# A change to a kernel

A Trainium2 kernel in raw Bass for eight cores. Each change is traced through the code before it is run; then its result is given, and at the end why.

## The inputs

From the reference program:

~~~python
kernel_name = 'mk_seq_preln_d1_jaxref_1024_1d2050'
def setup_inputs(seed: int = 0):
    np.random.seed(seed)
    _w = jnp.asarray
    def _L0_attn_setup():
        import jax, jax.numpy as jnp
        import numpy as np
        import math
        from functools import partial
        N_HEAD = 16
        CHUNK = 64
        key = jax.random.key(seed)
        ks = jax.random.split(key, 5)
        B, T, D = (4, 4096, 1024)
        s = 0.02
        return {'x': jax.random.normal(ks[0], (B, T, D), jnp.float32), 'Wq': jax.random.normal(ks[1], (D, D), jnp.float32) * s, 'Wk': jax.random.normal(ks[2], (D, D), jnp.float32) * s, 'Wv': jax.random.normal(ks[3], (D, D), jnp.float32) * s, 'Wo': jax.random.normal(ks[4], (D, D), jnp.float32) * s, 'alpha_raw': jnp.zeros((1, N_HEAD, 1, 1), jnp.float32), 'beta_raw': jnp.zeros((1, N_HEAD, 1, 1), jnp.float32)}
    _L0_attn_in = _L0_attn_setup()
    def _L0_ffn_setup():
        import jax, jax.numpy as jnp
        import numpy as np
        DM, NE, ES, ESZ = (1024, 16, 4, 64)
        BATCH, SEQ = (8, 2048)
        key = jax.random.key(seed)
        k = jax.random.split(key, 5)
        scale = 0.02
        return {'x': jax.random.normal(k[0], (BATCH, SEQ, DM), dtype=jnp.float32), 'controller': jax.random.normal(k[1], (DM, NE, ES), dtype=jnp.float32) * scale, 'f1': jax.random.normal(k[2], (DM, NE, ES, ESZ), dtype=jnp.float32) * scale, 'f2': jax.random.normal(k[3], (NE, ES, ESZ, DM), dtype=jnp.float32) * scale, 'bias': jax.random.normal(k[4], (NE, ES, ESZ), dtype=jnp.float32) * scale}
    _L0_ffn_in = _L0_ffn_setup()
    _d = {
        "L0_attn_x": _L0_attn_in["x"],
        "L0_attn_Wq": _L0_attn_in["Wq"],
        "L0_attn_Wk": _L0_attn_in["Wk"],
        "L0_attn_Wv": _L0_attn_in["Wv"],
        "L0_attn_Wo": _L0_attn_in["Wo"],
        "L0_attn_alpha_raw": _L0_attn_in["alpha_raw"],
        "L0_attn_beta_raw": _L0_attn_in["beta_raw"],
        "L0_ffn_controller": _L0_ffn_in["controller"],
        "L0_ffn_f1": _L0_ffn_in["f1"],
        "L0_ffn_f2": _L0_ffn_in["f2"],
        "L0_ffn_bias": _L0_ffn_in["bias"],
    }
    _x0 = _d["L0_attn_x"]
    _d["L0_attn_x"] = jax.random.normal(jax.random.fold_in(jax.random.key(seed), 1), (16, 2048, 1024), dtype=_x0.dtype)
    del _x0
    return _d
~~~

## The kernel

This version passes the check below. Parts that the changes do not touch are left out, as marked.

~~~python
import numpy as np
from contextlib import ExitStack
import concourse.bass as bass
import concourse.mybir as mybir
from concourse.bass_utils import run_bass_kernel_spmd
F32 = mybir.dt.float32
BF16 = mybir.dt.bfloat16
AF = mybir.ActivationFunctionType
ALU = mybir.AluOpType
AX = mybir.AxisListType.X
NCORE = 8
TC = 4096
D = 1024
NH = 16
NT = 32
NCONST = 16 * 14
PREP = 13
NY = 8
NR = 12
NPRE = 4
class Signal:
    def __init__(self, sem):
        self.sem = sem
        self.n = 0
    def on(self, ins, by=1):
        ins.then_inc(self.sem, by)
        self.n += by
        return self.n
def hrow(h):
    return (h % 2) * 8 + h // 2
def build_nc():
    nc = bass.Bass("TRN2", target_bir_lowering=False)
    ap = {}
    def din(name, shape):
        ap[name] = nc.dram_tensor(name, shape, F32, kind="ExternalInput").ap()
        return ap[name]
# ... lines 37 to 53 left out
    out_h = nc.dram_tensor("out", [TC, D], F32, kind="ExternalOutput").ap()
    x1_d = nc.dram_tensor("x1d", [TC, D], BF16, kind="Internal").ap()
    f1_d = nc.dram_tensor("f1d", [4096, D], BF16, kind="Internal").ap()
    f2_d = nc.dram_tensor("f2d", [4096, D], BF16, kind="Internal").ap()
    with ExitStack() as ctx:
        def sb(stack, name, shape, dt=BF16):
            return stack.enter_context(nc.sbuf_tensor(name, shape, dt))
        def ps(stack, name, shape, dt=F32):
            return stack.enter_context(nc.psum_tensor(name, shape, dt))
        def sem(name):
            return ctx.enter_context(nc.semaphore(name))
# ... lines 65 to 83 left out
def choice_load(y, env, n):
    y.dma_start(out=env["y_sb"][n % NY], in_=env["x1_d"][n * 128:n * 128 + 128, :]).then_inc(env["s_yx"][n % NY], 16)
def choice_stats(v, env, n):
    y, stat, bst = env["y_sb"][n % NY], env["s_ystat"], env["bst_y"]
    v.wait_ge(env["s_yx"][n % NY], 16 * (n // NY + 1))
    if n > 0:
        v.wait_ge(stat, 3 * n)
    if n > 1:
        v.wait_ge(env["s_yln"], 2 * n - 2)
    v.bn_stats(bst[:, 0:6], y[:, 0:512]).then_inc(stat, 1)
    v.bn_stats(bst[:, 6:12], y[:, 512:1024]).then_inc(stat, 1)
    v.wait_ge(stat, 3 * n + 2)
    v.bn_aggr(env["mv_y"][n % 2][:, 0:2], bst[:, 0:12]).then_inc(stat, 1)
def choice_ln(s, env, n):
    rstd, s_ln = env["rstd_y"][n % 2], env["s_yln"]
    s.wait_ge(env["s_ystat"], 3 * n + 3)
    if n > 1:
        s.wait_ge(env["s_y"], n - 1)
    s.activation(rstd[:, 0:1], env["mv_y"][n % 2][:, 1:2], AF.Ln, bias=env["cst"][:, 0:1]).then_inc(s_ln, 1)
    s.wait_ge(s_ln, 2 * n + 1)
    s.activation(rstd[:, 1:2], rstd[:, 0:1], AF.Exp, scale=-0.5).then_inc(s_ln, 1)
def choice_norm(v, env, n):
    y = env["y_sb"][n % NY]
    v.wait_ge(env["s_yln"], 2 * n + 2)
    v.tensor_scalar(y, y, env["mv_y"][n % 2][:, 0:1], env["rstd_y"][n % 2][:, 1:2],
                    ALU.subtract, ALU.mult).then_inc(env["s_y"], 1)
def phase_a(nc, ctx, sb, ps, sem, env):
    x_h, x1_d = env["x_h"], env["x1_d"]
# ... lines 112 to 136 left out
    s_q = sem("s_q")
    s_sq = sem("s_sq")
    s_kss = sem("s_kss")
    s_kmax = sem("s_kmax")
    s_rk = sem("s_rk")
    s_ktm = sem("s_ktm")
    s_tk = sem("s_tk")
    s_kfm = sem("s_kfm")
    s_ka = sem("s_ka")
    s_pg = sem("s_pg")
    s_g = sem("s_g")
    s_mask = sem("s_mask")
    s_pa = sem("s_pa")
    s_a = sem("s_a")
    s_ai = sem("s_ai")
    s_pb = sem("s_pb")
    s_b = sem("s_b")
    s_pw = sem("s_pw")
    s_w = sem("s_w")
    s_ph = sem("s_ph")
# ... lines 157 to 162 left out
    s_exp = sem("s_exp")
    s_ptm = sem("s_ptm")
    s_pden = sem("s_pden")
    s_lden = sem("s_lden")
# ... lines 167 to 170 left out
    s_o = sem("s_o")
    s_pwo = sem("s_pwo")
    s_x1 = sem("s_x1")
    with ExitStack() as pa:
# ... lines 175 to 178 left out
        mlo = sb(pa, "mlo", [128, 64])
        mup = sb(pa, "mup", [128, 64])
# ... lines 181 to 191 left out
        xn_fm = [sb(pa, f"xnf{b}", [128, 1024]) for b in range(2)]
        kaq_fm = [sb(pa, f"kaq{b}", [128, 2048]) for b in range(3)]
        kraw = sb(pa, "kraw", [128, 1024], F32)
        sq_sb = sb(pa, "sq_sb", [128, 1024], F32)
        kss = sb(pa, "kss", [128, 16], F32)
        rk = sb(pa, "rk", [128, 16], F32)
        k_tm = [sb(pa, f"kt{b}", [128, 1024]) for b in range(3)]
        k_fm = [sb(pa, f"kf{b}", [128, 1024]) for b in range(3)]
        v_tm = [sb(pa, f"vt{b}", [128, 1024]) for b in range(3)]
        g_sb = sb(pa, "g_sb", [128, 1024])
        A = [sb(pa, f"A{k}", [128, 1024]) for k in range(5)]
        AI5 = sb(pa, "AI5", [128, 1024])
        B = [sb(pa, f"B{k}", [128, 1024]) for k in range(5)]
        W = [sb(pa, f"W{k}", [128, 1024]) for k in range(2)]
        Wf = sb(pa, "Wf", [128, 1024])
        RHS = sb(pa, "RHS", [128, 1024])
        H_sb = sb(pa, "H_sb", [128, 1024])
        M_sb = sb(pa, "M_sb", [128, 1024])
        Ms_sb = sb(pa, "Ms_sb", [128, 1024])
        PT = [sb(pa, f"PT{b}", [128, 1024]) for b in range(2)]
        rden = sb(pa, "rden", [128, 1024], F32)
        Pn = sb(pa, "Pn", [128, 1024])
        o_fm = sb(pa, "o_fm", [128, 1024])
        x1_sb = [sb(pa, f"x1b{b}", [128, 1024]) for b in range(2)]
        psD0 = ps(pa, "psD0", [128, 512])
        psD1 = ps(pa, "psD1", [128, 512])
        psXY = ps(pa, "psXY", [128, 2048])
        psWW = ps(pa, "psW", [128, 1024])
        psX, psY, psW = psXY[:, 0:1024], psXY[:, 1024:2048], psWW[:, :]
        psT = psD0[:, :].bitcast(BF16)
        gram_scores = psXY[:, :].rearrange("p (h b c) -> p h b c", b=2, c=64)
        ka_fm = [kaq[:, 0:1024] for kaq in kaq_fm]
        q_fm = [kaq[:, 1024:2048] for kaq in kaq_fm]
        def heads(ap):
            return ap.rearrange("p (h c) -> p h c", c=64)
        def by_mask(m):
            return m[:, :].unsqueeze(1).broadcast_to([128, 16, 64])
        def home(h, s, k):
            return s if h % 2 == 0 or k % 2 == 0 else 1 - s
        def xbuf(t):
            return x_sb[(t + 3) % 7]
        def sync(y):
            def load_x(t, part):
                row = part // 2 * 2048 + t * 64 + part % 2 * 32
                y.dma_start(out=xbuf(t)[part * 32:part * 32 + 32, :], in_=x_h[row:row + 32, :]).then_inc(s_x[t % 7], 16)
            def store_x1(t, hf):
                y.wait_ge(s_x1, 2 * t + hf + 1)
                y.dma_start(out=x1_d[t * 128:t * 128 + 128, hf * 512:hf * 512 + 512],
                            in_=x1_sb[t % 2][:, hf * 512:hf * 512 + 512]).then_inc(s_x1st[t % 2], 16)
# ... lines 241 to 245 left out
            for i in range(0, NT + 3):
                if i + 3 < NT:
                    y.wait_ge(s_v, 2 * i + 1)
                    if i > 3:
                        y.wait_ge(s_x1, 2 * (i - 3))
                    load_x(i + 3, 0)
                    y.wait_ge(s_v, 2 * i + 2)
                    load_x(i + 3, 1)
                    y.wait_ge(s_q, 2 * i + 1)
                    load_x(i + 3, 2)
                    y.wait_ge(s_q, 2 * i + 2)
                    load_x(i + 3, 3)
                if i == NT:
                    y.wait_ge(s_x1, 2 * 28)
                    y.wait_ge(s_x1st[0], 32 * 3)
                    y.wait_ge(s_x1st[1], 32 * 3)
# ... lines 262 to 268 left out
        def pool(g):
# ... lines 270 to 289 left out
            def cast(u, part):
                if not 0 <= u < NT:
                    return
                w_h, w_d = (f1_h, f1_d) if part < 4 else (f2_h, f2_d)
                r, c = u * 128 + part % 4 // 2 * 64, part % 2 * 512
                g.dma_start(out=w_d[r:r + 64, c:c + 512], in_=w_h[r:r + 64, c:c + 512]).then_inc(s_cast, 16)
            for i in range(0, NT + 3):
                u, e, j = i - 2, i - 3, i - 1
                if 0 <= u < NT:
                    g.wait_ge(s_exp, u + 1)
                    g.tensor_tensor(heads(PT[u % 2][:, :]), heads(PT[u % 2][:, :]), by_mask(mj), ALU.mult).then_inc(s_ptm, 1)
                cast(u, 0)
                if 0 <= j < NT:
                    g.wait_ge(s_kfm, j + 1)
                    g.tensor_tensor(ka_fm[j % 3].rearrange("p (a t) -> p a t", a=8),
                                    k_fm[j % 3][:, :].rearrange("p (a t) -> p a t", a=8),
                                    nega[:, :].unsqueeze(2).broadcast_to([128, 8, 128]), ALU.mult).then_inc(s_ka, 1)
                if i < NT:
                    g.wait_ge(s_kraw, 2 * i + 2)
                    g.tensor_tensor(sq_sb[:], kraw[:], kraw[:], ALU.mult).then_inc(s_sq, 1)
                cast(u, 1)
                cast(u, 2)
                if 0 <= e < NT - 1:
                    g.wait_ge(s_m, e + 1)
                    g.tensor_tensor(Ms_sb[:, :].rearrange("p (s a c) -> p s a c", s=2, a=8),
                                    M_sb[:, :].rearrange("p (s a c) -> p s a c", s=2, a=8),
                                    b01[:, :].unsqueeze(1).unsqueeze(3).broadcast_to([128, 2, 8, 64]),
                                    ALU.mult).then_inc(s_ms, 1)
                cast(u, 3)
                if i < NT:
                    g.wait_ge(s_rk, 2 * i + 2)
                    g.tensor_tensor(heads(k_tm[i % 3][:, :]), heads(kraw[:, :]),
                                    rk[:, :].unsqueeze(2).broadcast_to([128, 16, 64]), ALU.mult).then_inc(s_ktm, 1)
                cast(u, 4)
                if 0 <= u < NT:
                    g.wait_ge(s_rec, u + 1)
                    if u > 0:
                        g.wait_ge(s_po, u)
                    g.tensor_tensor(Pn[:], PT[u % 2][:], rden[:], ALU.mult).then_inc(s_pn, 1)
                cast(u, 5)
                if 0 <= j < NT - 1:
                    g.wait_ge(s_g, j + 1)
                    g.tensor_tensor(heads(A[0][:, :]), heads(g_sb[:, :]), by_mask(mlo), ALU.mult).then_inc(s_mask, 1)
                cast(u, 6)
                if 0 <= j < NT - 1:
                    g.tensor_tensor(heads(B[0][:, :]), heads(g_sb[:, :]), by_mask(mup), ALU.mult).then_inc(s_mask, 1)
                cast(u, 7)
            g.wait_ge(s_cast, 16 * 8 * NT)
        def act(s):
            def ln_first(t):
                s.wait_ge(s_stat, 3 * t + 3)
                s.activation(rstd[:, 0:1], mv[:, 1:2], AF.Ln, bias=cst[:, 0:1]).then_inc(s_ln, 1)
            def ln_second(t):
                s.wait_ge(s_ln, 2 * t + 1)
                s.activation(rstd[:, 1:2], rstd[:, 0:1], AF.Exp, scale=-0.5).then_inc(s_ln, 1)
            def power_a(u, k, src):
                s.wait_ge(s_pa, 5 * u + k)
                s.copy(A[k][:], src).then_inc(s_a, 1)
            def power_b(u, k):
                s.wait_ge(s_pb, 4 * u + k)
                s.copy(B[k][:], psX).then_inc(s_b, 1)
            def k_half(i, hf):
                s.wait_ge(s_pk, 2 * i + hf + 1)
                s.copy(kraw[:, hf * 512:hf * 512 + 512], (psD0, psD1)[hf][:, :]).then_inc(s_kraw, 1)
            def v_half(i, hf):
                s.wait_ge(s_pv, 2 * i + hf + 1)
                s.copy(v_tm[i % 3][:, hf * 512:hf * 512 + 512], (psD0, psD1)[hf][:, :]).then_inc(s_v, 1)
            def q_half(i, hf):
                s.wait_ge(s_pq, 2 * i + hf + 1)
                s.copy(q_fm[i % 3][:, hf * 512:hf * 512 + 512], (psD0, psD1)[hf][:, :]).then_inc(s_q, 1)
            def o_copy(e):
                s.wait_ge(s_po, e + 1)
                s.copy(o_fm[:, :].rearrange("p (a s c) -> p s a c", a=8, s=2),
                       psY.rearrange("p (s a c) -> p s a c", s=2, a=8)).then_inc(s_o, 1)
            s.wait_ge(s_prep, 2)
            ln_first(0)
            ln_second(0)
            for i in range(-1, NT + 3):
# ... lines 368 to 392 left out
                if proj:
                    s.wait_ge(s_rk, 2 * i + 1)
                    s.activation(rk[:], rk[:], AF.Exp, scale=-0.5).then_inc(s_rk, 1)
                if i + 2 < NT:
                    ln_first(i + 2)
# ... lines 398 to 401 left out
                if attend:
                    s.wait_ge(s_pden, u + 1)
                    if u > 0:
                        s.wait_ge(s_pn, u)
                    s.activation(rden[:], psY, AF.Ln).then_inc(s_lden, 1)
                if i + 2 < NT:
                    ln_second(i + 2)
                if attend:
                    s.wait_ge(s_lden, u + 1)
                    s.activation(rden[:], rden[:], AF.Exp, scale=-1.0).then_inc(s_rec, 1)
                if i == -1:
                    s.wait_ge(s_const, NCONST)
                    s.activation(ab_sb[:, :], ab_sb[:, :], AF.Exp, scale=-1.0).then_inc(s_esig, 1)
                if 0 <= j < NT:
                    s.wait_ge(s_pg, j + 1)
                    if j < NT - 1:
                        s.copy(heads(g_sb[:, :]), gram_scores[:, :, 0, :]).then_inc(s_g, 1)
                    s.activation(heads(PT[j % 2][:, :]), gram_scores[:, :, 1, :], AF.Exp, scale=0.125).then_inc(s_exp, 1)
                if proj:
                    q_half(i, 1)
                if solve:
                    power_a(u, 4, psY)
                    power_b(u, 4)
                if i >= NT + 1:
                    choice_ln(s, env, 2 * (i - NT - 1))
                    choice_ln(s, env, 2 * (i - NT - 1) + 1)
        def pe(t):
            def k_part(i, hf, lo, hi):
                if lo == 0 and hf == 0:
                    t.wait_ge(s_xfm, i + 1)
                    if i > 3:
                        t.wait_ge(s_x1, 2 * (i - 4) + 1)
                    elif i > 0:
                        t.wait_ge(s_kfm, i)
                if lo == 0 and hf == 1:
                    if i > 3:
                        t.wait_ge(s_x1, 2 * (i - 4) + 2)
                    elif i > 0:
                        t.wait_ge(s_q, 2 * i)
                for kc in range(lo, hi):
                    ins = t.matmul((psD0, psD1)[hf][:, :], xn_fm[i % 2][:, kc * 128:(kc + 1) * 128],
                                   wk_sb[:, kc * 1024 + hf * 512:kc * 1024 + hf * 512 + 512],
                                   start=(kc == 0), stop=(kc == 7))
                if hi == 8:
                    ins.then_inc(s_pk, 1)
            def v_part(i, hf, lo, hi):
                if lo == 0:
                    t.wait_ge(s_kraw, 2 * i + hf + 1)
                for kc in range(lo, hi):
                    ins = t.matmul((psD0, psD1)[hf][:, :], xn_fm[i % 2][:, kc * 128:(kc + 1) * 128],
                                   wv_sb[:, kc * 1024 + hf * 512:kc * 1024 + hf * 512 + 512],
                                   start=(kc == 0), stop=(kc == 7))
                if hi == 8:
                    ins.then_inc(s_pv, 1)
            def x_turn(i):
                t.wait_ge(s_xn, i + 1)
                if i > 0:
                    t.wait_ge(s_v, 2 * i - 1)
                for kc in range(8):
                    ins = t.transpose(psT[:, kc * 128:(kc + 1) * 128], xn_tm[:, kc * 128:(kc + 1) * 128], ident_bf[:])
                ins.then_inc(s_tx, 1)
            def q_part(i, hf, lo, hi):
                if lo == 0:
                    if hf == 1:
                        t.wait_ge(s_v, 2 * i + 2)
                    elif i + 1 < NT:
                        t.wait_ge(s_xfm, i + 2)
                    else:
                        t.wait_ge(s_v, 2 * i + 1)
                for oc in range(lo, hi):
                    col = hf * 512 + oc * 128
                    for kc in range(8):
                        ins = t.matmul((psD0, psD1)[hf][:, oc * 128:oc * 128 + 128],
                                       wq_sb[:, kc * 1024 + col:kc * 1024 + col + 128],
                                       xn_fm[i % 2][:, kc * 128:(kc + 1) * 128],
                                       start=(kc == 0), stop=(kc == 7))
                if hi == 4:
                    ins.then_inc(s_pq, 1)
            def k_turn(i):
                t.wait_ge(s_ktm, i + 1)
                t.wait_ge(s_q, 2 * i + 1)
                for oc in range(8):
                    ins = t.transpose(psT[:, oc * 128:(oc + 1) * 128], k_tm[i % 3][:, oc * 128:(oc + 1) * 128],
                                      ident_bf[:])
                ins.then_inc(s_tk, 1)
            def wo_half(e, hf):
                t.wait_ge(s_o, e + 1)
                if hf == 0:
                    t.wait_ge(s_kfm, min(e + 4, NT))
                    if e + 3 >= NT:
                        t.wait_ge(s_x1, 2 * (e - 1) + 1)
                else:
                    t.wait_ge(s_q, 2 * min(e + 4, NT))
                    if e + 3 >= NT:
                        t.wait_ge(s_x1, 2 * (e - 1) + 2)
                for oc in range(8):
                    ins = t.matmul((psD0, psD1)[hf][:, :], o_fm[:, oc * 128:(oc + 1) * 128],
                                   wo_sb[:, oc * 1024 + hf * 512:oc * 1024 + hf * 512 + 512],
                                   start=(oc == 0), stop=(oc == 7))
                ins.then_inc(s_pwo, 1)
            def gram_and_scores(j):
                t.wait_ge(s_ka, j + 1)
                t.wait_ge(s_q, 2 * j + 2)
                if j > 0:
                    t.wait_ge(s_b, 4 * (j - 1) + 3)
                    t.wait_ge(s_lden, j)
                for h in range(NH):
                    r, hr = (h % 2) * 64, hrow(h)
                    for s in range(2):
                        c = (h // 2) * 128 + s * 64
                        ins = t.matmul(psXY[s * 64:s * 64 + 64, hr * 128:hr * 128 + 128], k_fm[j % 3][r:r + 64, c:c + 64],
                                       kaq_fm[j % 3][:, :].rearrange("p (b x) -> p b x", b=2)[r:r + 64, :, c:c + 64],
                                       start=True, stop=True, tile_position=(r, s * 64))
                ins.then_inc(s_pg, 1)
            def power(u, k, left, right, dst, width, s_done):
                for h in range(NH):
                    hr = hrow(h)
                    for s in range(2):
                        r, c = home(h, s, k) * 64, home(h, s, k + 1) * 64
                        ins = t.matmul(dst[c:c + 64, hr * 64:hr * 64 + width],
                                       left[k][r:r + 64, hr * 64:hr * 64 + 64],
                                       right[k][r:r + 64, hr * 64:hr * 64 + width],
                                       start=True, stop=True, tile_position=(r, c))
                ins.then_inc(s_done, 1)
            def power_a(u, k):
                if k == 1:
                    t.wait_ge(s_mask, 2 * u + 2)
                    if u > 0:
                        t.wait_ge(s_o, u)
                    power(u, 0, B, A, psY, 64, s_pa)
                elif k == 2 or k == 3:
                    t.wait_ge(s_b, 4 * u + k - 1)
                    power(u, k - 1, B, A, psX, 64, s_pa)
                elif k == 4:
                    if u + 2 < NT:
                        t.wait_ge(s_g, u + 2)
                    t.wait_ge(s_exp, u + 2)
                    power(u, 3, B, A, psY, 64, s_pa)
                else:
                    t.wait_ge(s_b, 4 * u + 4)
                    power(u, 4, B, A, psX, 32, s_pa)
            def power_b(u, k):
                if k == 1:
                    if u > 0:
                        t.wait_ge(s_ai, u)
                elif k < 4:
                    t.wait_ge(s_a, 4 * u + k)
                power(u, k - 1, A, B, psX, 64, s_pb)
            def factor(u, k):
                if k > 0:
                    t.wait_ge(s_w, 6 * u + k)
                elif u > 0:
                    t.wait_ge(s_m, u)
                def w_old(r, h):
                    if k == 0:
                        return k_tm[u % 3][r:r + 64, h * 64:h * 64 + 64]
                    return W[(k + 1) % 2][r:r + 64, hrow(h) * 64:hrow(h) * 64 + 64]
                if k < 5:
                    for par in range(2):
                        for half in range(2):
                            r, c = half * 64, (half if par == 0 else 1 - half) * 64
                            if k == 0:
                                old = k_tm[u % 3][:, :].rearrange("p (a b c) -> p b a c", a=8, b=2)[r:r + 64, par, :, :]
                            else:
                                old = W[(k + 1) % 2][r:r + 64, par * 512:par * 512 + 512]
                            t.matmul(psW[c:c + 64, par * 512:par * 512 + 512], ident_bf[r:r + 64, r:r + 64], old,
                                     start=True, stop=False, tile_position=(r, c), skip_group_check=True)
                if k == 0:
                    t.wait_ge(s_mask, 2 * u + 1)
                elif k < 5:
                    t.wait_ge(s_a, 4 * u + k)
                else:
                    t.wait_ge(s_ai, u + 1)
                left = A[k] if k < 5 else AI5
                for h in range(NH):
                    hr = hrow(h)
                    for s in range(2):
                        r, c = home(h, s, k) * 64, home(h, s, k + 1) * 64
                        ins = t.matmul(psW[c:c + 64, hr * 64:hr * 64 + 64], left[r:r + 64, hr * 64:hr * 64 + 64],
                                       w_old(r, h), start=(k == 5), stop=True, tile_position=(r, c),
                                       skip_group_check=True)
                ins.then_inc(s_pw, 1)
            def state_m(e):
                t.wait_ge(s_w, 6 * e + 6)
                t.wait_ge(s_rhs, e + 1)
                for h in range(NH):
                    p, hr = (h % 2) * 64, hrow(h)
                    for s in range(2):
                        c = s * 512 + (h // 2) * 64
                        ins = t.matmul(psW[p:p + 64, c:c + 64], RHS[s * 64:s * 64 + 64, hr * 64:hr * 64 + 64],
                                       Wf[s * 64:s * 64 + 64, hr * 64:hr * 64 + 64],
                                       start=True, stop=True, tile_position=(s * 64, p))
                ins.then_inc(s_pm, 1)
            def state_h(e):
                t.wait_ge(s_a, 4 * (e + 1) + 1)
                for h in range(NH):
                    p, hr = (h % 2) * 64, hrow(h)
                    for s in range(2):
                        c = s * 512 + (h // 2) * 64
                        ins = t.matmul(psY[p:p + 64, c:c + 64], Wf[s * 64:s * 64 + 64, hr * 64:hr * 64 + 64],
                                       RHS[s * 64:s * 64 + 64, hr * 64:hr * 64 + 64],
                                       start=True, stop=True, tile_position=(s * 64, p))
                ins.then_inc(s_ph, 1)
            def k_by_h(u):
                t.wait_ge(s_ka, u + 1)
                if u > 0:
                    t.wait_ge(s_h, u)
# ... lines 609 to 619 left out
            def row_sums(u):
                t.wait_ge(s_ptm, u + 1)
                if u < NT - 1:
                    t.wait_ge(s_rhs, u + 1)
                else:
                    t.wait_ge(s_o, u)
                for hf in range(2):
                    ins = t.matmul(psY[:, hf * 512:hf * 512 + 512], onesblk[:], PT[u % 2][:, hf * 512:hf * 512 + 512],
                                   start=True, stop=True)
                ins.then_inc(s_pden, 1)
            def o_value(u, s, h):
                p, hr = (h % 2) * 64, hrow(h)
                c = s * 512 + (h // 2) * 64
                return t.matmul(psY[p:p + 64, c:c + 64], v_tm[u % 3][s * 64:s * 64 + 64, h * 64:h * 64 + 64],
                                Pn[s * 64:s * 64 + 64, hr * 64:hr * 64 + 64],
                                start=False, stop=True, tile_position=(s * 64, p), skip_group_check=True)
            def queries(e):
                if e < NT - 1:
                    t.wait_ge(s_a, 4 * e + 4)
                else:
                    t.wait_ge(s_lden, e + 1)
                if e > 0:
                    t.wait_ge(s_ms, e)
# ... lines 643 to 651 left out
            def values(e):
                t.wait_ge(s_pn, e + 1)
                t.wait_ge(s_pqm, e + 1)
                for h in range(NH):
                    o_value(e, 0, h)
                    ins = o_value(e, 1, h)
                ins.then_inc(s_po, 1)
            t.wait_ge(s_ident, 16)
            for i in range(-1, NT + 3):
# ... lines 661 to 715 left out
                    power_b(u, 3)
                    factor(u, 1)
                if attend:
                    row_sums(u)
                if proj:
                    q_part(i, 1, 0, 2)
                    k_turn(i)
                if solve:
                    factor(u, 2)
                if 0 <= i - 1 < NT:
                    gram_and_scores(i - 1)
                if proj:
                    q_part(i, 1, 2, 4)
                if i == 3:
                    t.wait_ge(s_wo, 16)
                if ends:
                    wo_half(e, 0)
                if solve:
                    power_a(u, 4)
                    factor(u, 3)
                    power_b(u, 4)
                if ends:
                    wo_half(e, 1)
        def dve(v):
            def stats(t):
                xt = xbuf(t)
                v.wait_ge(s_x[t % 7], 64 * (t // 7 + 1))
                if t > 0:
                    v.wait_ge(s_ln, 2 * t)
                v.bn_stats(bst[:, 0:6], xt[:, 0:512]).then_inc(s_stat, 1)
                v.bn_stats(bst[:, 6:12], xt[:, 512:1024]).then_inc(s_stat, 1)
            def gather_stats(t):
                v.wait_ge(s_stat, 3 * t + 2)
                v.bn_aggr(mv[:, 0:2], bst[:, 0:12]).then_inc(s_stat, 1)
            def normal(t):
                v.wait_ge(s_ln, 2 * t + 2)
                if t > 0:
                    v.wait_ge(s_tx, t)
                v.tensor_scalar(xn_tm[:], xbuf(t)[:], mv[:, 0:1], rstd[:, 1:2],
                                ALU.subtract, ALU.mult).then_inc(s_xn, 1)
            def factor(u, k):
                v.wait_ge(s_pw, 6 * u + k + 1)
                v.tensor_copy((Wf if k == 5 else W[k % 2])[:], psW[:, 0:1024]).then_inc(s_w, 1)
            def x1_half(e, hf):
                if hf == 0:
                    if e > 1:
                        v.wait_ge(s_x1st[e % 2], 32 * (e // 2))
                v.wait_ge(s_pwo, 2 * e + hf + 1)
                v.tensor_add(x1_sb[e % 2][:, hf * 512:hf * 512 + 512], xbuf(e)[:, hf * 512:hf * 512 + 512],
                             (psD0, psD1)[hf][:, :]).then_inc(s_x1, 1)
            prep = Signal(s_prep)
            prep.on(v.memset(ones3[:], 1.0))
# ... lines 768 to 770 left out
            normal(0)
            prep.on(v.memset(onesblk[:], 0.0))
            prep.on(v.memset(H_sb[:], 0.0))
            prep.on(v.memset(M_sb[:], 0.0))
            zero = prep.on(v.memset(Ms_sb[:], 0.0))
            v.wait_ge(s_prep, zero)
            prep.on(v.memset(onesblk[0:64, 0:64], 1.0))
            prep.on(v.memset(onesblk[64:128, 64:128], 1.0))
            for i in range(-1, NT + 3):
                u, e = i - 2, i - 3
                proj = 0 <= i < NT
                solve = 0 <= u < NT - 1
                ends = 0 <= e < NT
                state = 0 <= e < NT - 1
                if state:
                    v.wait_ge(s_pa, 5 * e + 5)
                    v.tensor_tensor(heads(AI5[:, :])[:, :, 0:32], heads(psX)[:, :, 0:32],
                                    eye2[:, 0:32].unsqueeze(1).broadcast_to([128, 16, 32]), ALU.add).then_inc(s_ai, 1)
                    factor(e, 4)
# ... lines 790 to 798 left out
                if 0 <= e < NT - 2:
                    v.wait_ge(s_ph, e + 1)
                    v.tensor_add(H_sb[:], H_sb[:], psY).then_inc(s_h, 1)
                if proj:
                    v.wait_ge(s_sq, i + 1)
                    v.reduce_sum(kss[:, :].unsqueeze(2), heads(sq_sb[:, :]), axis=AX).then_inc(s_kss, 1)
                if i + 1 < NT:
                    v.wait_ge(s_tx, i + 2)
# ... lines 807 to 814 left out
                if solve:
                    v.wait_ge(s_pkh, u + 1)
                    v.tensor_add(RHS[:, :].rearrange("p (b a c) -> p b a c", b=2, a=8),
                                 v_tm[u % 3][:, :].rearrange("p (a b c) -> p b a c", a=8, b=2),
                                 psY.rearrange("p (b a c) -> p b a c", b=2, a=8)).then_inc(s_rhs, 1)
                    factor(u, 1)
                if proj:
                    v.wait_ge(s_tk, i + 1)
                    v.tensor_copy(k_fm[i % 3][:], psT).then_inc(s_kfm, 1)
                if solve:
                    factor(u, 2)
                if i == NT + 2:
                    choice_norm(v, env, 0)
                    choice_norm(v, env, 1)
                    choice_stats(v, env, 2)
                if ends:
                    x1_half(e, 0)
                if i == NT + 1:
                    choice_stats(v, env, 0)
                if i == NT + 2:
                    choice_stats(v, env, 3)
# ... lines 836 to 863 left out
def phase_b(nc, ctx, sb, ps, sem, env):
# ... lines 865 to 879 left out
    s_pg = sem("b_pg")
# ... lines 881 to 895 left out
    with ExitStack() as pb:
        R = sb(pb, "R", [128, 65536])
# ... lines 898 to 905 left out
        P = [ps(pb, f"P{b}", [128, 1024]) for b in range(4)]
# ... lines 907 to 919 left out
        def place(e):
            return R_expert[:, :, e // 32, :, e % 32, :]
        def half_tiles(ap):
            return ap.rearrange("p (c t g) -> p c t g", c=4, t=32)
        def gather_place(n, q):
            return R_tile[:, 4 * q:4 * q + 4, n % 16, :, :].rearrange("p cb h r -> p h cb r")
        def gathered_ps(q):
            return P[q % 2][:, 0:1024].rearrange("p (h cb r) -> p h cb r", h=2, cb=4)
        def slot(p):
            r = p % NR
            if r >= 10:
                return env["xy_sb"][r - 8][:, :].bitcast(BF16)
            at = (0, 1, 4, 5, 6, 7, 8, 9, 2, 3)[r] * 2048
            return ring[:, at:at + 2048]
        def w1(p):
            return slot(p)[:, 0:1024]
        def w2(p):
            return slot(p)[:, 1024:2048]
        def landed(m):
            p = m % 32
            return 32 * (m // 32 * ((31 - p % NR) // NR + 1) + p // NR + 1)
        def sync(y):
            def load_y(n):
                if n >= NY:
                    y.wait_ge(s_pg, 4 * (n - NY + 1))
                choice_load(y, env, n)
            def load_pair(m):
                p = m % 32
                if p >= NR:
                    y.wait_ge(s_pf2, 2 * (m - NR + 1))
                y.dma_start(out=w1(p), in_=f1_d[p * 128:p * 128 + 128, :]).then_inc(s_w[p % NR], 16)
                y.dma_start(out=w2(p), in_=f2_d[p * 128:p * 128 + 128, :]).then_inc(s_w[p % NR], 16)
            def load_xs(n):
                if n % 16 >= 4:
                    y.wait_ge(s_outf, n - 3)
                y.dma_start(out=xs_sb[n % 4], in_=x1_d[n * 128:n * 128 + 128, :]).then_inc(s_xs[n % 4], 16)
            def store(n):
                y.wait_ge(s_outf, n + 1)
                y.dma_start(out=out_h[n * 64:n * 64 + 64, :], in_=outf_sb[n % 3][0:64, :]).then_inc(s_out[n % 3], 16)
                y.dma_start(out=out_h[2048 + n * 64:2048 + n * 64 + 64, :],
                            in_=outf_sb[n % 3][64:128, :]).then_inc(s_out[n % 3], 16)
            for n in range(6, NY):
                load_y(n)
            for half in range(2):
# ... lines 964 to 970 left out
                for k in range(2):
                    y.wait_ge(s_pg, 4 * (16 * half + 14 + 2 * k))
                    load_pair(32 * half + 10 + k)
                for p in range(NR, 32):
# ... lines 975 to 988 left out
        def pool(g):
            def select(n):
                g.wait_ge(s_permT, n + 1)
                if n > 2:
                    g.wait_ge(s_pg, 4 * (n - 2))
                    g.wait_ge(s_tps, n - 2)
                g.tensor_tensor(psel_sb[n % 3][:, :].rearrange("p (e g) -> p e g", g=4),
                                permT_sb[:, :].unsqueeze(2).broadcast_to([128, 64, 4]),
                                gmask_sb[:, :].unsqueeze(1).broadcast_to([128, 64, 4]),
                                ALU.mult).then_inc(s_psel, 1)
            for half in range(2):
                for j in range(16):
                    select(16 * half + j)
        def act(s):
            def gathered(n, q):
                s.wait_ge(s_pg, 4 * n + q + 1)
                h = 1 if q == 3 else 2
                s.copy(gather_place(n, q)[:, 0:h, :, :], gathered_ps(q)[:, 0:h, :, :]).then_inc(s_ga, 1)
            def relu(m):
                s.wait_ge(s_pf1, m + 1)
                if m > 1:
                    s.wait_ge(s_pf2, 2 * (m - 1))
                s.activation(inner_sb[m % 2][:], psF[m % 2], AF.Relu,
                             bias=bias_sb[:, m % 32:m % 32 + 1]).then_inc(s_relu, 1)
            for half in range(2):
                for j in range(-2, 18):
                    n = 16 * half + j
                    if 0 <= j - 2:
                        gathered(n - 2, 0)
                        gathered(n - 2, 1)
                        gathered(n - 2, 2)
                    if NPRE <= j + 4 < 16:
                        choice_ln(s, env, n + 4)
                    if 0 <= j - 2:
                        gathered(n - 2, 3)
                relu(32 * half)
                for p in range(32):
                    m = 32 * half + p
                    if p + 1 < 32:
                        relu(m + 1)
                    for hf in range(2):
                        u = 2 * m + hf
                        s.wait_ge(s_pf2, u + 1)
                        s.copy(place(2 * p + 1)[:, 4 * hf:4 * hf + 4, :, :],
                               half_tiles(P[u % 3][:, 512:1024])).then_inc(s_ia, 1)
                    if half == 0 and 17 <= p < 17 + 3 * NPRE and p % 3 == 2:
                        choice_ln(s, env, 16 + (p - 17) // 3)
                for tl in range(16):
                    n = 16 * half + tl
                    for k in (1, 3):
                        s.wait_ge(s_pt, 4 * n + k + 1)
                        s.copy(rows_sb[k], rows_ps[k]).then_inc(s_sa, 1)
        def pe(t):
            def y_turn(n):
                t.wait_ge(s_y, n + 1)
                if n > 0:
                    t.wait_ge(s_yf, n)
                for c in range(8):
                    ins = t.transpose(psYT[:, c * 128:(c + 1) * 128], y_sb[n % NY][:, c * 128:(c + 1) * 128], ident_bf[:])
                ins.then_inc(s_ty, 1)
            def logits(n):
                t.wait_ge(s_yf, n + 1)
                if n > 0:
                    t.wait_ge(s_perm, n)
                for c in range(8):
                    t.matmul(psL, ctrl_sb[:, c * 64:(c + 1) * 64], yf_sb[n % 2][:, c * 128:(c + 1) * 128],
                             start=(c == 0), stop=False)
                t.matmul(psL, ones3[:], tie_sb[:], start=False, stop=True).then_inc(s_log, 1)
            def perm_turn(n):
                t.wait_ge(s_perm, n + 1)
                if n > 0:
                    t.wait_ge(s_permT, n)
                t.transpose(psPT, perm_sb[:], ident_bf[0:64, 0:64]).then_inc(s_tp, 1)
            def psel_turn(n):
                t.wait_ge(s_psel, n + 1)
                if n > 0:
                    t.wait_ge(s_pselT, n)
                for b in range(2):
                    ins = t.transpose(psST[:, b * 128:(b + 1) * 128], psel_sb[n % 3][:, b * 128:(b + 1) * 128],
                                      ident_bf[:])
                ins.then_inc(s_tps, 1)
            def gather(n, q):
                if 4 * n + q > 1:
                    t.wait_ge(s_ga, 4 * n + q - 1)
                if n > 0 and q == 1:
                    t.wait_ge(s_gv, n)
                for cc in range(2):
                    for h in range(2):
                        ins = t.matmul(P[q % 2][:, h * 512 + cc * 256:h * 512 + cc * 256 + 256],
                                       y_sb[n % NY][h * 64:h * 64 + 64, (2 * q + cc) * 128:(2 * q + cc) * 128 + 128],
                                       psel_sb[n % 3][h * 64:h * 64 + 64, :],
                                       start=True, stop=True, tile_position=(h * 64, 0))
                ins.then_inc(s_pg, 1)
            def layer1(m):
                t.wait_ge(s_w[m % 32 % NR], landed(m))
                if m > 1:
                    t.wait_ge(s_relu, m - 1)
                for c in range(8):
                    for j in range(2):
                        ins = t.matmul(psF[m % 2][j * 64:j * 64 + 64, :],
                                       w1(m % 32)[:, c * 128 + j * 64:c * 128 + j * 64 + 64],
                                       place(2 * (m % 32) + j)[:, c, :, :],
                                       start=(c == 0), stop=(c == 7), tile_position=(0, j * 64))
                ins.then_inc(s_pf1, 1)
# ... lines 1093 to 1106 left out
            def rows(n, k):
                if n % 16 > 0:
                    if k % 2 == 0:
                        t.wait_ge(s_sv, 2 * (n - 1) + k // 2 + 1)
                    else:
                        t.wait_ge(s_sa, 2 * (n - 1) + k // 2 + 1)
                for c in range(8):
                    ins = t.transpose(rows_ps[k][:, c * 128:(c + 1) * 128],
                                      R_tile[:, 2 * c + k // 2, n % 16, k % 2, :], ident_bf[:])
                ins.then_inc(s_pt, 1)
# ... lines 1117 to 1177 left out
        def dve(v):
            def add_x1(n):
                v.wait_ge(s_psc, n + 1)
                v.wait_ge(s_xs[n % 4], 16 * (n // 4 + 1))
                if n > 2:
                    v.wait_ge(s_out[n % 3], 32 * (n // 3))
                v.tensor_add(outf_sb[n % 3], xs_sb[n % 4], P[n % 2][:, 0:1024]).then_inc(s_outf, 1)
            for half in range(2):
                for j in range(-2, 18):
                    n = 16 * half + j
                    if NPRE <= j + 3 < 16:
                        choice_norm(v, env, n + 3)
                    if j + 2 < 16:
                        v.wait_ge(s_ty, n + 3)
                        v.tensor_copy(yf_sb[n % 2][:], psYT).then_inc(s_yf, 1)
                    if NPRE <= j + 4 < 16:
                        choice_stats(v, env, n + 4)
                    if 0 <= j + 1 < 16:
                        v.wait_ge(s_log, n + 2)
                        v.reduce_max(mx_sb[:, :].unsqueeze(2), log3, axis=AX).then_inc(s_max, 1)
                        v.wait_ge(s_max, n + 2)
                        if n + 1 > 0:
                            v.wait_ge(s_tp, n + 1)
                        v.tensor_tensor(perm_sb[:, :].rearrange("p (a b) -> p a b", b=16), log3,
                                        mx_sb[:, :].unsqueeze(2).broadcast_to([64, 8, 16]),
                                        ALU.is_equal).then_inc(s_perm, 1)
                    if 0 <= j < 16:
                        v.wait_ge(s_tp, n + 1)
                        if n > 0:
                            v.wait_ge(s_psel, n)
                        v.tensor_copy(permT_sb[:], psPT).then_inc(s_permT, 1)
                    if 0 <= j - 1 < 16:
                        v.wait_ge(s_tps, n)
                        v.tensor_copy(pselT_sb[:, ((n - 1) % 16) * 256:((n - 1) % 16) * 256 + 256],
                                      psST).then_inc(s_pselT, 1)
                    if 0 <= j - 2:
                        v.wait_ge(s_pg, 4 * (n - 2) + 4)
                        v.tensor_copy(gather_place(n - 2, 3)[:, 1, :, :], gathered_ps(3)[:, 1, :, :]).then_inc(s_gv, 1)
                for p in range(32):
                    m = 32 * half + p
                    for hf in range(2):
                        u = 2 * m + hf
                        v.wait_ge(s_pf2, u + 1)
                        v.tensor_copy(place(2 * p)[:, 4 * hf:4 * hf + 4, :, :],
                                      half_tiles(P[u % 3][:, 0:512])).then_inc(s_iv, 1)
                    if half == 0 and 16 <= p < 16 + 3 * NPRE and p % 3 == 1:
                        choice_stats(v, env, 16 + (p - 16) // 3)
                    if half == 0 and 18 <= p < 18 + 3 * NPRE and p % 3 == 0:
                        choice_norm(v, env, 16 + (p - 18) // 3)
                for tl in range(16):
                    n = 16 * half + tl
                    for k in (0, 2):
                        v.wait_ge(s_pt, 4 * n + k + 1)
                        v.tensor_copy(rows_sb[k], rows_ps[k]).then_inc(s_sv, 1)
                        if tl > 0 and k == 2:
                            add_x1(n - 1)
                add_x1(16 * half + 15)
# ... lines 1235 to 1240 left out
def _in_parts(a, n):
    parts = []
    for _ in range(n):
        parts.append((a.view(np.uint32) & np.uint32(0xFFFF0000)).view(np.float32))
        a = a - parts[-1]
    return parts
def _consts():
    ident = np.eye(128, dtype=np.float32)
    maskj = np.triu(np.ones((64, 64), np.float32))
    masklo = np.tril(np.ones((64, 64), np.float32), -1)
    maskup = np.triu(np.ones((64, 64), np.float32), 1)
    tie = np.tile(np.linspace(0.0, 1e-6, 16, dtype=np.float32), 8)
    tie = np.stack(_in_parts(tie, 3))
    gmask = (np.arange(128)[:, None] % 64 // 16 == np.arange(4)[None, :]).astype(np.float32)
    return ident, maskj, masklo, maskup, tie, gmask
def _by_parity(raw):
    r = np.asarray(raw, np.float32).reshape(8, 2)
    return np.ascontiguousarray(np.repeat(r.T, 64, axis=0))
# ... lines 1259 to 1288 left out
~~~

## The check

Each version is built for the chip and then run in the instruction-level simulator with its race detector on. The run must end, and the outputs must be finite and agree with the reference within bounds. A version can fail by a data race, a semaphore race, a deadlock, NaN or inf, wrong values, a read of memory that it has not written, or a refusal by the build. The simulator fills memory that was never written with NaN and refuses most reads of bytes that still belong to an earlier tile.

## Change 1, to the kernel above

~~~diff
--- before.py
+++ after.py
@@ -144,7 +144,7 @@
     s_kfm = sem("s_kfm")
     s_ka = sem("s_ka")
     s_pg = sem("s_pg")
-    s_g = sem("s_g")
+    s_psco = sem("s_psco")
     s_mask = sem("s_mask")
     s_pa = sem("s_pa")
     s_a = sem("s_a")
@@ -198,7 +198,6 @@
         k_tm = [sb(pa, f"kt{b}", [128, 1024]) for b in range(3)]
         k_fm = [sb(pa, f"kf{b}", [128, 1024]) for b in range(3)]
         v_tm = [sb(pa, f"vt{b}", [128, 1024]) for b in range(3)]
-        g_sb = sb(pa, "g_sb", [128, 1024])
         A = [sb(pa, f"A{k}", [128, 1024]) for k in range(5)]
         AI5 = sb(pa, "AI5", [128, 1024])
         B = [sb(pa, f"B{k}", [128, 1024]) for k in range(5)]
@@ -219,7 +218,6 @@
         psWW = ps(pa, "psW", [128, 1024])
         psX, psY, psW = psXY[:, 0:1024], psXY[:, 1024:2048], psWW[:, :]
         psT = psD0[:, :].bitcast(BF16)
-        gram_scores = psXY[:, :].rearrange("p (h b c) -> p h b c", b=2, c=64)
         ka_fm = [kaq[:, 0:1024] for kaq in kaq_fm]
         q_fm = [kaq[:, 1024:2048] for kaq in kaq_fm]
         def heads(ap):
@@ -327,12 +325,7 @@
                         g.wait_ge(s_po, u)
                     g.tensor_tensor(Pn[:], PT[u % 2][:], rden[:], ALU.mult).then_inc(s_pn, 1)
                 cast(u, 5)
-                if 0 <= j < NT - 1:
-                    g.wait_ge(s_g, j + 1)
-                    g.tensor_tensor(heads(A[0][:, :]), heads(g_sb[:, :]), by_mask(mlo), ALU.mult).then_inc(s_mask, 1)
                 cast(u, 6)
-                if 0 <= j < NT - 1:
-                    g.tensor_tensor(heads(B[0][:, :]), heads(g_sb[:, :]), by_mask(mup), ALU.mult).then_inc(s_mask, 1)
                 cast(u, 7)
             g.wait_ge(s_cast, 16 * 8 * NT)
         def act(s):
@@ -413,10 +406,8 @@
                     s.wait_ge(s_const, NCONST)
                     s.activation(ab_sb[:, :], ab_sb[:, :], AF.Exp, scale=-1.0).then_inc(s_esig, 1)
                 if 0 <= j < NT:
-                    s.wait_ge(s_pg, j + 1)
-                    if j < NT - 1:
-                        s.copy(heads(g_sb[:, :]), gram_scores[:, :, 0, :]).then_inc(s_g, 1)
-                    s.activation(heads(PT[j % 2][:, :]), gram_scores[:, :, 1, :], AF.Exp, scale=0.125).then_inc(s_exp, 1)
+                    s.wait_ge(s_psco, j + 1)
+                    s.activation(heads(PT[j % 2][:, :]), heads(psY), AF.Exp, scale=0.125).then_inc(s_exp, 1)
                 if proj:
                     q_half(i, 1)
                 if solve:
@@ -484,35 +475,42 @@
                     ins = t.transpose(psT[:, oc * 128:(oc + 1) * 128], k_tm[i % 3][:, oc * 128:(oc + 1) * 128],
                                       ident_bf[:])
                 ins.then_inc(s_tk, 1)
-            def wo_half(e, hf):
-                t.wait_ge(s_o, e + 1)
-                if hf == 0:
-                    t.wait_ge(s_kfm, min(e + 4, NT))
-                    if e + 3 >= NT:
-                        t.wait_ge(s_x1, 2 * (e - 1) + 1)
-                else:
-                    t.wait_ge(s_q, 2 * min(e + 4, NT))
-                    if e + 3 >= NT:
-                        t.wait_ge(s_x1, 2 * (e - 1) + 2)
-                for oc in range(8):
+            def wo_part(e, hf, lo, hi):
+                if lo == 0:
+                    t.wait_ge(s_o, e + 1)
+                    if hf == 0:
+                        t.wait_ge(s_kfm, min(e + 4, NT))
+                        if e + 3 >= NT:
+                            t.wait_ge(s_x1, 2 * (e - 1) + 1)
+                    else:
+                        t.wait_ge(s_q, 2 * min(e + 4, NT))
+                        if e + 3 >= NT:
+                            t.wait_ge(s_x1, 2 * (e - 1) + 2)
+                for oc in range(lo, hi):
                     ins = t.matmul((psD0, psD1)[hf][:, :], o_fm[:, oc * 128:(oc + 1) * 128],
                                    wo_sb[:, oc * 1024 + hf * 512:oc * 1024 + hf * 512 + 512],
                                    start=(oc == 0), stop=(oc == 7))
-                ins.then_inc(s_pwo, 1)
-            def gram_and_scores(j):
-                t.wait_ge(s_ka, j + 1)
-                t.wait_ge(s_q, 2 * j + 2)
-                if j > 0:
-                    t.wait_ge(s_b, 4 * (j - 1) + 3)
-                    t.wait_ge(s_lden, j)
+                if hi == 8:
+                    ins.then_inc(s_pwo, 1)
+            def k_products(j, dst, right, s_done):
                 for h in range(NH):
                     r, hr = (h % 2) * 64, hrow(h)
                     for s in range(2):
                         c = (h // 2) * 128 + s * 64
-                        ins = t.matmul(psXY[s * 64:s * 64 + 64, hr * 128:hr * 128 + 128], k_fm[j % 3][r:r + 64, c:c + 64],
-                                       kaq_fm[j % 3][:, :].rearrange("p (b x) -> p b x", b=2)[r:r + 64, :, c:c + 64],
+                        ins = t.matmul(dst[s * 64:s * 64 + 64, hr * 64:hr * 64 + 64], k_fm[j % 3][r:r + 64, c:c + 64],
+                                       right[r:r + 64, c:c + 64],
                                        start=True, stop=True, tile_position=(r, s * 64))
-                ins.then_inc(s_pg, 1)
+                ins.then_inc(s_done, 1)
+            def gram(j):
+                t.wait_ge(s_ka, j + 1)
+                if j > 0:
+                    t.wait_ge(s_b, 4 * (j - 1) + 3)
+                k_products(j, psX, ka_fm[j % 3], s_pg)
+            def scores(j):
+                t.wait_ge(s_q, 2 * j + 2)
+                if j > 0:
+                    t.wait_ge(s_lden, j)
+                k_products(j, psY, q_fm[j % 3], s_psco)
             def power(u, k, left, right, dst, width, s_done):
                 for h in range(NH):
                     hr = hrow(h)
@@ -533,8 +531,7 @@
                     t.wait_ge(s_b, 4 * u + k - 1)
                     power(u, k - 1, B, A, psX, 64, s_pa)
                 elif k == 4:
-                    if u + 2 < NT:
-                        t.wait_ge(s_g, u + 2)
+                    t.wait_ge(s_b, 4 * u + 3)
                     t.wait_ge(s_exp, u + 2)
                     power(u, 3, B, A, psY, 64, s_pa)
                 else:
@@ -546,6 +543,8 @@
                         t.wait_ge(s_ai, u)
                 elif k < 4:
                     t.wait_ge(s_a, 4 * u + k)
+                elif u + 2 < NT:
+                    t.wait_ge(s_mask, 2 * (u + 2))
                 power(u, k - 1, A, B, psX, 64, s_pb)
             def factor(u, k):
                 if k > 0:
@@ -722,20 +721,23 @@
                     k_turn(i)
                 if solve:
                     factor(u, 2)
+                if 0 <= i - 1 < NT - 1:
+                    gram(i - 1)
                 if 0 <= i - 1 < NT:
-                    gram_and_scores(i - 1)
+                    scores(i - 1)
                 if proj:
                     q_part(i, 1, 2, 4)
                 if i == 3:
                     t.wait_ge(s_wo, 16)
                 if ends:
-                    wo_half(e, 0)
+                    wo_part(e, 0, 0, 8)
+                    wo_part(e, 1, 0, 4)
                 if solve:
                     power_a(u, 4)
                     factor(u, 3)
                     power_b(u, 4)
                 if ends:
-                    wo_half(e, 1)
+                    wo_part(e, 1, 4, 8)
         def dve(v):
             def stats(t):
                 xt = xbuf(t)
@@ -777,7 +779,7 @@
             prep.on(v.memset(onesblk[0:64, 0:64], 1.0))
             prep.on(v.memset(onesblk[64:128, 64:128], 1.0))
             for i in range(-1, NT + 3):
-                u, e = i - 2, i - 3
+                u, e, j = i - 2, i - 3, i - 1
                 proj = 0 <= i < NT
                 solve = 0 <= u < NT - 1
                 ends = 0 <= e < NT
@@ -823,6 +825,10 @@
                     v.tensor_copy(k_fm[i % 3][:], psT).then_inc(s_kfm, 1)
                 if solve:
                     factor(u, 2)
+                if 0 <= j < NT - 1:
+                    v.wait_ge(s_pg, j + 1)
+                    v.tensor_tensor(heads(A[0][:, :]), heads(psX), by_mask(mlo), ALU.mult).then_inc(s_mask, 1)
+                    v.tensor_tensor(heads(B[0][:, :]), heads(psX), by_mask(mup), ALU.mult).then_inc(s_mask, 1)
                 if i == NT + 2:
                     choice_norm(v, env, 0)
                     choice_norm(v, env, 1)
~~~

### Trace

1. The hunks in order.
 - `s_g` is replaced by `s_psco`, so the semaphore count is unchanged.
 - `g_sb` goes (2 KiB per partition freed), and so does the view `gram_scores`.
 - Pool loses both mask products and `wait_ge(s_g, j + 1)`.
 - act loses the copy to `g_sb`. Its exp now waits `s_psco` and reads `heads(psY)`.
 - pe: `wo_half` becomes `wo_part`. `gram_and_scores` becomes `gram` (psX, `s_pg`) and `scores` (psY, `s_psco`).
 - pe: `power_a` k=4 swaps its `s_g` wait for `s_b` 4u+3. `power_b` k=4 gains `s_mask` 2(u+2).
 - pe loop: `gram` runs for j below 31, `scores` for j below 32, and the first half of `wo_part(e, 1)` moves ahead of `power_a(u, 4)`.
 - dve: `j` is defined, and two `tensor_tensor` read psX and write A[0] and B[0].

2. Layout. The old product put head row hr at columns hr*128 with gram at b=0 and scores at b=1. The new ones put each at hr*64 in its own 1024 columns. psX spans two banks and psY the next two, and a 64-column output never crosses a bank. `heads(psX)[:, hr, :]` is gram of row hr, the same order `A[0]` is read in (`left[k][..., hr * 64: ...]`). `right[r:r + 64, c:c + 64]` on `ka_fm` or `q_fm` is the same slice as b=0 or b=1 before. The values match: the masks are applied to fp32 before one rounding to bf16, where earlier the rounding came first, and the masks hold only 0 and 1.

3. Do two row tiles meet in one bank? The Trainium skill's PSUM page says different row tiles must not write one bank together. Here r = (h % 2)*64, and `hrow` gives even heads rows 0-7 (first bank) and odd heads rows 8-15 (second bank). Row tile 0 therefore stays in one bank and row tile 64 in the other, in psX and in psY alike.

4. psX before `gram(j)`. In trip i, u = j-1. The last psX writer is `power_b(u, 3)`, read by act's copy to B[3], which increments `s_b` to 4u+3. `gram` waits `4 * (j - 1) + 3`, the same number. j=0 has no earlier user. For j=15, u=14 the wait is 59.

5. psX after `gram(j)`. The next writer is `power_b(u, 4)`, which waits `s_mask` 2(u+2) = 2(j+1), both DVE reads done. First trip: `gram(0)` runs at i=1 with no solve. At i=2, `power_b(0, 1)` reads B[0], and `power_a(0, 1)` holds `wait_ge(s_mask, 2)`; their mutual order is in a left-out part of pe, which is unchanged. Last trip: u=30 has u+2=32, no wait and no `gram(31)`. There `power_a(30, 4)` has already waited `s_b` 123, the read of `power_b(30, 3)`. Each trip has its release.

6. `power_a(u, 4)` operands are A[3] and B[3]. B[3] is `s_b` 4u+3, now waited directly. A[3] is `s_a` 4u+3, waited by `power_b(u, 3)` earlier on the same queue. For psY it waits `s_exp` u+2, the reader of `scores(u + 1)`; for u=30 that is 32, which act reaches.

7. psY before `scores(j)`. `row_sums(u)` wrote it and act's Ln reads it, giving `s_lden` = u+1 = j, exactly what is waited. After `scores(0)` at i=1, a later psY writer at i=2 must follow exp(0). The old mask chain carried only `s_g`, issued before the exp, so dropping it removes no ordering with the exp. `k_part(2, 1)` waits `s_q` 4, whose increment comes from `q_half(1, 1)`, behind exp(0) on act's strict FIFO queue. Its place before the psY writer is left out, but that stretch of pe has no edit.

8. Does `scores(31)` read k_fm too early, having lost `s_ka`? For j below 31, `gram(j)` just before waits `s_ka` j+1, which follows `s_kfm`. For j=31 at i=32, pe has passed `wo_part(28, 0)` at i=31 with `wait_ge(s_kfm, min(32, 32))`. k_fm for 31 has therefore landed, and q_fm by `s_q` 64.

9. A[0], B[0] overwrites. Readers for u=j-1 are `power_a`/`power_b` k=1 and `factor(u, 0)`, all of which must issue before `factor(u, 2)` since each later k waits on results of the earlier. `gram(j)` follows `factor(u, 2)`, and matmuls complete in program order, so `s_pg` j+1 covers them. `s_mask` is now raised by DVE alone, A[0] then B[0], matching `2 * u + 1` and `2 * u + 2`.

10. Operand legality. Each new DVE op has one PSUM input (psX, fp32) and one SBUF mask, with a bf16 SBUF output. VectorE may take one PSUM input. `by_mask` is a zero-step middle dim, as with `eye2` in the AI5 op.

11. Are `mlo` and `mup` landed for DVE? Their loads are left out. act waits `s_const` NCONST at i=-1, ahead of `k_half(0)`; the chain kraw, `s_ktm`, `s_tk`, `s_kfm`, `s_ka`, gram, `s_pg` then leads to DVE's first use at i=1. If the masks count in `s_const`, they are ordered. If instead Pool waits for them before its products, `s_ka` carries that. No printed line opens a gap.

12. Pool without its `s_g` wait: what can run early? Trip i begins with `s_exp` i-1, meaning `scores(i-2)`, which sits after `gram(i-2)` on pe. That is stronger than the dropped `s_g` i-1. Only `cast(u, 6)` and `cast(u, 7)` move ahead, and they touch DRAM staging of f2. k_tm[i%3], last read by `factor(i-3, 0)` in pe trip i-1, precedes `scores(i-2)`; ka_fm likewise, since `k_by_h(j-3)` runs two pe trips earlier.

13. Deadlock. DVE's new `s_pg` wait sits before `x1_half(e, 0)`. Could act be stuck at `ln_first(i + 2)` on a DVE statistic behind it? In the old order `x1_half(e, 0)` waited `s_pwo`, which sat behind `gram_and_scores` with its `s_b` and `s_lden` waits, so anything act needs before those already precedes that place on DVE. pe's new `s_mask` wait needs only gram, and the DVE lines before it need no pe work behind gram. No cycle forms.

14. `wo_part(e, 1, 0, 4)` waits `s_q` 2(i+1), from `q_half(i, 1)` behind exp(j). Both need only pe work already issued. psD1 stays open over `power_a`, `factor` and `power_b`, which use psX, psY and psW, so no bits of its bank are cleared. In the tail, `s_x1` 2(e-1)+2 comes from the previous trip. `s_pwo` rises once per half, under `hi == 8`.

15. PT[j%2] reuse: act waits `s_pn` u = j-1 in trip i=j+1, so `Pn` for j-2 is finished. `s_pg` now ends at 31, and its printed DVE wait also tops out at 31. Nothing printed still names `s_g`, `g_sb` or `gram_scores`.

16. Weighing: no fault was found. The riskiest new access is DVE's read of psX against the next psX writer, closed by `t.wait_ge(s_mask, 2 * (u + 2))`. The remaining doubt is the unseen mask load and unseen uses of `s_pg`. The forecast is that the version passes.

Verdict before the run: it passes the check (chance of passing: 88 in 100).

### Result

The version passed the check.

## Why change 1 passed

A near version failed with a data race:

~~~text
PsumBankConflict: PSUM bank conflict (core 0): DVE READ(psXY) and the earlier Activation READ(psXY) both use PSUM bank 2, partitions 0-31, and nothing orders them: the earlier instruction is Activation instruction #25 and engine DVE is only synchronized with Activation instructions through #23.
Prior Instruction I-1200 : ACT Activation out=[dt.bfloat16@PT0_set:[[1024, 128], [1, 1024]]] in=[dt.float32@psXY_set+64:[[2048, 128], [128, 16], [1, 64]], 0, 0.125, 0] func=ActivationFunctionType.Exp  update:S[s_exp]++1
[cut]
~~~

From that version to this one (the hunks that bear on the fault; 3 others are left out):

~~~diff
--- before.py
+++ after.py
@@ -145,4 +145,5 @@
     s_ka = sem("s_ka")
     s_pg = sem("s_pg")
+    s_psco = sem("s_psco")
     s_mask = sem("s_mask")
     s_pa = sem("s_pa")
@@ -218,5 +219,4 @@
         psX, psY, psW = psXY[:, 0:1024], psXY[:, 1024:2048], psWW[:, :]
         psT = psD0[:, :].bitcast(BF16)
-        gram_scores = psXY[:, :].rearrange("p (h b c) -> p h b c", b=2, c=64)
         ka_fm = [kaq[:, 0:1024] for kaq in kaq_fm]
         q_fm = [kaq[:, 1024:2048] for kaq in kaq_fm]
@@ -407,6 +407,6 @@
                     s.activation(ab_sb[:, :], ab_sb[:, :], AF.Exp, scale=-1.0).then_inc(s_esig, 1)
                 if 0 <= j < NT:
-                    s.wait_ge(s_pg, j + 1)
-                    s.activation(heads(PT[j % 2][:, :]), gram_scores[:, :, 1, :], AF.Exp, scale=0.125).then_inc(s_exp, 1)
+                    s.wait_ge(s_psco, j + 1)
+                    s.activation(heads(PT[j % 2][:, :]), heads(psY), AF.Exp, scale=0.125).then_inc(s_exp, 1)
                 if proj:
                     q_half(i, 1)
@@ -476,33 +476,40 @@
                                       ident_bf[:])
                 ins.then_inc(s_tk, 1)
-            def wo_half(e, hf):
-                t.wait_ge(s_o, e + 1)
-                if hf == 0:
-                    t.wait_ge(s_kfm, min(e + 4, NT))
-                    if e + 3 >= NT:
-                        t.wait_ge(s_x1, 2 * (e - 1) + 1)
-                else:
-                    t.wait_ge(s_q, 2 * min(e + 4, NT))
-                    if e + 3 >= NT:
-                        t.wait_ge(s_x1, 2 * (e - 1) + 2)
-                for oc in range(8):
+            def wo_part(e, hf, lo, hi):
+                if lo == 0:
+                    t.wait_ge(s_o, e + 1)
+                    if hf == 0:
+                        t.wait_ge(s_kfm, min(e + 4, NT))
+                        if e + 3 >= NT:
+                            t.wait_ge(s_x1, 2 * (e - 1) + 1)
+                    else:
+                        t.wait_ge(s_q, 2 * min(e + 4, NT))
+                        if e + 3 >= NT:
+                            t.wait_ge(s_x1, 2 * (e - 1) + 2)
+                for oc in range(lo, hi):
                     ins = t.matmul((psD0, psD1)[hf][:, :], o_fm[:, oc * 128:(oc + 1) * 128],
                                    wo_sb[:, oc * 1024 + hf * 512:oc * 1024 + hf * 512 + 512],
                                    start=(oc == 0), stop=(oc == 7))
-                ins.then_inc(s_pwo, 1)
-            def gram_and_scores(j):
-                t.wait_ge(s_ka, j + 1)
-                t.wait_ge(s_q, 2 * j + 2)
-                if j > 0:
-                    t.wait_ge(s_b, 4 * (j - 1) + 3)
-                    t.wait_ge(s_lden, j)
+                if hi == 8:
+                    ins.then_inc(s_pwo, 1)
+            def k_products(j, dst, right, s_done):
                 for h in range(NH):
                     r, hr = (h % 2) * 64, hrow(h)
                     for s in range(2):
                         c = (h // 2) * 128 + s * 64
-                        ins = t.matmul(psXY[s * 64:s * 64 + 64, hr * 128:hr * 128 + 128], k_fm[j % 3][r:r + 64, c:c + 64],
-                                       kaq_fm[j % 3][:, :].rearrange("p (b x) -> p b x", b=2)[r:r + 64, :, c:c + 64],
+                        ins = t.matmul(dst[s * 64:s * 64 + 64, hr * 64:hr * 64 + 64], k_fm[j % 3][r:r + 64, c:c + 64],
+                                       right[r:r + 64, c:c + 64],
                                        start=True, stop=True, tile_position=(r, s * 64))
-                ins.then_inc(s_pg, 1)
+                ins.then_inc(s_done, 1)
+            def gram(j):
+                t.wait_ge(s_ka, j + 1)
+                if j > 0:
+                    t.wait_ge(s_b, 4 * (j - 1) + 3)
+                k_products(j, psX, ka_fm[j % 3], s_pg)
+            def scores(j):
+                t.wait_ge(s_q, 2 * j + 2)
+                if j > 0:
+                    t.wait_ge(s_lden, j)
+                k_products(j, psY, q_fm[j % 3], s_psco)
             def power(u, k, left, right, dst, width, s_done):
                 for h in range(NH):
@@ -538,4 +544,6 @@
                 elif k < 4:
                     t.wait_ge(s_a, 4 * u + k)
+                elif u + 2 < NT:
+                    t.wait_ge(s_mask, 2 * (u + 2))
                 power(u, k - 1, A, B, psX, 64, s_pb)
             def factor(u, k):
@@ -714,6 +722,8 @@
                 if solve:
                     factor(u, 2)
+                if 0 <= i - 1 < NT - 1:
+                    gram(i - 1)
                 if 0 <= i - 1 < NT:
-                    gram_and_scores(i - 1)
+                    scores(i - 1)
                 if proj:
                     q_part(i, 1, 2, 4)
@@ -817,6 +828,6 @@
                 if 0 <= j < NT - 1:
                     v.wait_ge(s_pg, j + 1)
-                    v.tensor_tensor(heads(A[0][:, :]), gram_scores[:, :, 0, :], by_mask(mlo), ALU.mult).then_inc(s_mask, 1)
-                    v.tensor_tensor(heads(B[0][:, :]), gram_scores[:, :, 0, :], by_mask(mup), ALU.mult).then_inc(s_mask, 1)
+                    v.tensor_tensor(heads(A[0][:, :]), heads(psX), by_mask(mlo), ALU.mult).then_inc(s_mask, 1)
+                    v.tensor_tensor(heads(B[0][:, :]), heads(psX), by_mask(mup), ALU.mult).then_inc(s_mask, 1)
                 if i == NT + 2:
                     choice_norm(v, env, 0)
~~~

The riskiest spot is the moment after the two products, when DVE masks the gram while Activation takes the exp of the scores. No semaphore orders those two reads in either version. The PSUM page of the Trainium skill decides it: two engines on one bank and quadrant collide, reads against reads included, whatever the columns.

The near version wrote `hr * 128` into psXY, so each 512-column bank held gram and scores of four head rows. DVE read `gram_scores[:, :, 0, :]` while Activation read `gram_scores[:, :, 1, :]`. The message names that pair: DVE READ(psXY) against Activation READ(psXY), bank 2, partitions 0-31, with I-1200 the exp at `psXY_set+64`.

Here `k_products(j, psX, ...)` and `k_products(j, psY, ...)` use disjoint bank pairs. DVE reads `heads(psX)` and the exp reads `heads(psY)`, so the pair needs no order. The starting kernel had the interleaved layout too, but both reads there sat on Activation's FIFO queue.

psX is then guarded by `s_b` 4(j-1)+3 before gram, and before `power_b(u, 4)` by `t.wait_ge(s_mask, 2 * (u + 2))`. No run on a chip is shown.

The trace in hindsight. The forecast was right. Step 2 decided it by placing gram in psX and scores in psY, two banks each; steps 4 and 5 closed the releases, with 59 for j=15 and 123 for u=30 both recounting correctly. The trace never set DVE's read of psX against Activation's concurrent read of psY, the pair of reads that the near version failed on when both were in psXY; only the layout in step 2 covers it. Steps 5, 7 and 11 touched left-out lines: the order of `power_b(0, 1)` and `power_a(0, 1)`, the next psY writer after `scores(0)`, and the loads of `mlo` and `mup`. The pass settles those three for the simulator. Step 13's argument from `x1_half(e, 0)` covers only trips from i=3 on, since `ends` is false at i=1 and i=2, where DVE's new wait already runs; the pass shows no deadlock there.

To carry over. When a PSUM read moves from one engine to another, list which engine reads each bank and quadrant at that moment: results interleaved in one bank and quadrant are safe with a single FIFO reader but collide with two unordered readers, even at disjoint columns.
